# A change to a kernel

A Trainium2 kernel in raw Bass. Each change is traced through the code before it is run; then its result is given, and at the end why.

## The inputs

From the reference program:

~~~python
kernel_name = 'mk_adj_preln_d2_adj_256_10ca76'
~~~

The reference program's inputs, by name, type and shape:

~~~text
x: float32 [8, 2048, 256]
adj: int32 [2048, 2048]
L0_gnn_Wq: float32 [256, 256]
L0_gnn_bq: float32 [256]
L0_gnn_Wk: float32 [256, 256]
L0_gnn_bk: float32 [256]
L0_gnn_Wv: float32 [256, 256]
L0_gnn_bv: float32 [256]
L0_gnn_Wo: float32 [256, 256]
L0_gnn_bo: float32 [256]
L0_gnn_gamma: float32 [256]
L0_gnn_beta: float32 [256]
L1_gnn_W: float32 [4, 256, 64]
L1_gnn_a: float32 [4, 128]
~~~

## The kernel

This version passes the check below. Parts that the changes do not touch are left out, as marked.

~~~python
from contextlib import ExitStack
import concourse.bass as bass
from concourse import mybir
ALU = mybir.AluOpType
ACT = mybir.ActivationFunctionType
AX = mybir.AxisListType
F32 = mybir.dt.float32
F32R = mybir.dt.float32r
BF16 = mybir.dt.bfloat16
I32 = mybir.dt.int32
I8 = mybir.dt.int8
F8 = mybir.dt.float8e4
P = 128
F = 256
FH = F // P
N = 2048
NB = 8
H = 4
D = F // H
PAIRS = H // 2
BLK = N // P
TW = 512
T = N // TW
TB = TW // P
CHUNK = 256
KPC = CHUNK // P
# ... lines 27 to 34 left out
CPH = CH // 2
BSTEPS = T * STEPS
GPH = CPH * PAIRS
GROUPS = BSTEPS // KPC
# ... lines 39 to 43 left out
GAP, GAPG = 18, 9
MASK_AT = 15
STATS_AT = (-32, -25, -18, -11)
H_AT = (-27, -20, -13, -6)
READ_AT, INV_AT, SPLIT_AT = 2, (2, 2, 3, 3), 4
PICKS = ((5, 1), (6, 0), (6, 1), (7, 1), (8, 0), (8, 1), (9, 1), (10, 1))
RES_AT, HB_AT = 1, 4
OUT_AT, STAT2_AT, AGGR2_AT, RSQRT2_AT = 11, 12, 14, (15, 15, 16, 17)
YN_AT, AFFINE_AT = (19, 21), 28
TAILG = GROUPS + AFFINE_AT + 2
XSTATS_AT, RSQRT_AT, TURN_AT = (6, 8, 22, 24), (54, 55, 56, 57), (58, 59, 60, 61)
def ln_moments(dve, link, mv, stats, eps_var, rows, n):
    for j in range(n):
        ins = dve.bn_stats(stats[:, j, :], rows(j))
    link(ins)
    dve.memset(eps_var, 0.0)
    for j in range(n):
        ins = dve.bn_aggr(mv[:, j, :], stats[:, j, :])
    link(ins)
def ln_rsqrt(dve, link, part, y, a, eps_var, mv):
    if part == 0:
        link(dve.tensor_scalar(eps_var, mv[:, :, 1], EPS, None, ALU.add))
        link(dve.tensor_scalar(y.bitcast(I32), eps_var.bitcast(I32), -0.5, MAGIC, ALU.mult, ALU.add))
    else:
        link(dve.scalar_tensor_tensor(out=a, in0=y, scalar=-0.5, in1=y, op0=ALU.mult, op1=ALU.mult))
        link(dve.tensor_tensor(a, a, eps_var, ALU.mult))
        link(dve.scalar_tensor_tensor(out=y, in0=a, scalar=1.5, in1=y, op0=ALU.add, op1=ALU.mult))
def linker(dve, chain, before, part=None):
    count = [0 if part is None else 2 + (2 + 3 * (part - 1) if part else 0)]
    def link(ins):
        count[0] += 1
# ... lines 75 to 81 stand in the diff
        def ps(name, shape, dt=F32):
# ... lines 83 to 97 stand in the diff
        v_sb = sb("v_sb", [P, BLK, F])
        stats = sb("stats", [P, TB, 6])
        mv = sb("mv", [P, BLK, 2])
        var = sb("var", [P, BLK])
# ... lines 102 to 107 left out
        r_f = sb("r_f", [P, TW])
        r_s = sb("r_s", [P, TW], F32R)
        ctxT = sb("ctxT", [P, PAIRS, TW])
        xr = sb("xr", [P, 2, TB, F])
        hy = sb("hy", [P, 2, TB, F])
        st2 = sb("st2", [P, TB, 6])
        mv2 = sb("mv2", [P, TB, 2])
# ... lines 115 to 120 stand in the diff
        psM = ps("psM", [P, TW])
        const_in = sem("const_in")
# ... lines 123 to 126 left out
        ident_done = sem("ident_done")
        consts_done = sem("consts_done")
        pool_chain = sem("pool_chain")
        x_in = [sem(f"x_in{i}") for i in range(T)]
        ln_chain, ln2_chain = sem("ln_chain"), sem("ln2_chain")
        stats_done = sem("stats_done")
        h_done = sem("h_done")
        tr_done = sem("tr_done")
        hT_done = [sem(f"hT_done{c}") for c in range(FH)]
# ... lines 136 to 138 left out
        v_done = sem("v_done")
        qproj_done = sem("qproj_done")
        q_done = sem("q_done")
# ... lines 142 to 153 left out
        norm_done = sem("norm_done")
# ... lines 155 to 159 left out
        y_done = sem("y_done")
        stats2_done = sem("stats2_done")
# ... lines 162 to 167 stand in the diff
        STRIPS, LATE = BLK // 2, 10
        def strip_at(m):
# ... lines 170 to 172 left out
        x1_v = x1.rearrange("b (t j p) f -> b t p j f", p=P, j=TB)
        HALVES = 2 * T
# ... lines 175 to 187 left out
        def tile_at(k, off):
            t, r = divmod(k - off, 2 * GPH)
            return t - 1 if r == 0 and 1 <= t <= T else None
        def picked(k, where):
# ... lines 192 to 200 stand in the diff
            return K_AT[t - 1] + 1 if t else 0
        def tile_of(v, b, t):
            return v[b:b + 1, t:t + 1].rearrange("o q p j f -> (o q p) j f")
        block = ctx.enter_context(nc.Block())
        @block.sync
        def _(sp):
# ... lines 207 to 218 left out
            def load_residual(b, t):
                n = b * T + t
                if n >= 2:
                    sp.wait_ge(o_done, n - 1)
                else:
                    sp.wait_ge(strip_done, (T - 1) * STRIPS)
                sp.dma_start(xr[:, n % 2], tile_of(x_v, b, t)).then_inc(xr_in[n % 2], 16)
            def store(b, t):
# ... lines 227 to 232 stand in the diff
                sp.dma_start(dst, src.rearrange("(c p) n -> p c n", p=P)).then_inc(const_in, 16)
            sp.dma_start(b_q[:, :], bq).then_inc(const_in, 16)
            sp.dma_start(b_k[:, :], bk).then_inc(const_in, 16)
            for dst, src in ((b_v, bv), (b_o, bo), (g_row, gamma), (be_row, beta)):
                sp.dma_start(dst[:, :], src.partition_broadcast(P)).then_inc(const_in, 16)
# ... lines 238 to 243 stand in the diff
                        load_x(1, t)
                load_strip(m)
            load_residual(0, 0)
            load_residual(0, 1)
            for b in range(nb):
                for t in range(T):
# ... lines 250 to 261 stand in the diff
            def chain(ins):
                count[0] += 1
                ins.then_inc(pool_chain, 1)
                pool.wait_ge(pool_chain, count[0])
            chain(pool.memset(ident[:, :], 0.0))
            pool.affine_select(out=ident[:, :], in_=ident[:, :], compare_op=ALU.not_equal, fill=1.0,
                               base=0, pattern=[[-1, P]], channel_multiplier=1).then_inc(ident_done, 1)
# ... lines 269 to 359 left out
        def _(act):
# ... lines 361 to 384 left out
            def follow(b, k):
# ... lines 386 to 410 left out
                for i in range(2):
                    t = tile_at(k, YN_AT[i])
                    if t is not None:
                        n = b * T + t
                        act.wait_ge(stats2_done, n + 1)
                        for j in (2 * i, 2 * i + 1):
                            ins = act.activation(hy[:, n % 2, j, :], hy[:, n % 2, j, :], ACT.Identity,
# ... lines 418 to 423 stand in the diff
                if v in H_AT:
                    turn_h(0, H_AT.index(v))
                prepare(0, v)
                if v == MASK_AT:
                    act.wait_ge(adj_in[1], 16)
                    act.activation(mask[:, 8:16, 0:TW], stage[1], ACT.Copy,
                                   bias=-CLIP_RAW, scale=2 * CLIP_RAW).then_inc(mask_done[1], 1)
            act.wait_ge(mask_done[0], 1)
            act.wait_ge(mask_done[1], 1)
            for b in range(nb):
                for k in groups_of(b):
# ... lines 435 to 438 left out
                    if k < GROUPS:
                        for s in (2 * k, 2 * k + 1):
                            n = b * BSTEPS + s
                            act.wait_ge(clip_done, n + 1)
                            act.activation(e_sb[:, n % ES], e_sb[:, n % ES], ACT.Exp, scale=SCALE).then_inc(exp_done, 1)
                    if b + 1 < nb:
                        if k in TURN_AT:
# ... lines 446 to 451 stand in the diff
            def link(ins):
                count[0] += 1
                ins.then_inc(ln_chain, 1)
                dve.wait_ge(ln_chain, count[0])
# ... lines 456 to 557 left out
            def norm_output(b, k):
# ... lines 559 to 573 left out
                for part in range(4):
                    if tile_at(k, RSQRT2_AT[part]) is not None:
                        ln_rsqrt(dve, link2, part, rs2[:, :], tmp2[:, :], var2[:, :], mv2)
# ... lines 577 to 582 stand in the diff
                first_norms(v)
                prepare(0, v)
                if v == MASK_AT:
                    dve.wait_ge(adj_in[0], 16)
                    dve.tensor_scalar(mask[:, 0:8, 0:TW], stage[0], 2 * CLIP_RAW, -CLIP_RAW,
                                      ALU.mult, ALU.add).then_inc(mask_done[0], 1)
# ... lines 589 to 591 left out
            for b in range(nb):
                for k in groups_of(b):
# ... lines 594 to 604 left out
                        norm_output(bb, kk)
                    if b + 1 < nb:
# ... lines 607 to 612 stand in the diff
                for c in range(FH):
                    ins = pe.matmul(out, left(c), right(c), start=c == 0, stop=c == FH - 1)
                return ins
            def turn(b, t, first):
                pe.wait_ge(h_done, b * T + t + 1)
# ... lines 618 to 625 left out
            def prepare(b, v, first):
                n = b * (T * PAIRS)
                for t in range(T):
# ... lines 629 to 647 left out
                    if 0 <= j < TB // 2:
                        pe.wait_ge(k_done, n + t * PAIRS + j + 1)
                        for a in range(2):
                            nodes = slice((2 * j + a) * P, (2 * j + a + 1) * P)
                            ins = product(psS[:, 1, j, a * F:(a + 1) * F], lambda c: hT[:, t % 2, c, nodes],
                                          lambda c: w_s[:, FH + c, :])
                        ins.then_inc(vproj_done, 1)
            def scores(b, s):
# ... lines 656 to 661 stand in the diff
                if s == 1:
                    pe.wait_ge(v_done, (b + 1) * (BLK // 2))
                for i in range(2):
                    rows = slice(64 * i, 64 * i + 64)
# ... lines 666 to 680 left out
            def denominators(b, ch):
# ... lines 682 to 691 left out
                else:
                    pe.wait_ge(esum_done, q + PAIRS)
# ... lines 694 to 696 left out
                ins.then_inc(sums_done, 1)
            def broadcast(b, half, i):
# ... lines 699 to 704 stand in the diff
                    pe.wait_ge(norm_done, h * GPH + i)
                rows = slice(64 * (i % PAIRS), 64 * (i % PAIRS) + 64)
                pe.matmul(psM[:, :], pick[rows, i, :], r_s[rows, :], start=True, stop=True).then_inc(bcast_done, 1)
            def project(b, k):
                for j in range(2):
                    t = tile_at(k, OUT_AT + j)
                    if t is not None:
                        n = b * T + t
                        if j == 0:
                            pe.wait_ge(ctx_done, b * CTX + ctx_until(2 * GPH * (t + 1) - 1))
                        else:
                            pe.wait_ge(y_done, 2 * n + 1)
                        for a in range(2):
                            col = (2 * j + a) * P
                            for pair in range(PAIRS):
# ... lines 720 to 725 stand in the diff
            for v in range(GAP):
                prepare(0, v, True)
            pe.wait_ge(consts_done, 1)
            for b in range(nb):
                for k in groups_of(b):
# ... lines 731 to 747 left out
                    for bb, kk in alive(b, k):
                        project(bb, kk)
# ... lines 750 to 787 stand in the diff
        def ps(name, shape, dt=F32):
# ... lines 789 to 801 stand in the diff
        var = sb("var1", [P, BLK])
# ... lines 803 to 810 stand in the diff
        mx_p = sb("mx_p", [P, H])
# ... lines 812 to 820 stand in the diff
        rden = sb("rden", [P, 2, TB])
        o_sb = sb("o_sb", [P, BLK, F])
        em = sb("em", [P, 2, TB, F])
        xo = sb("xo", [P, TB, F])
# ... lines 825 to 858 stand in the diff
        mid_done = sem("mid_done")
        xy_done = sem("xy_done")
# ... lines 861 to 875 left out
        out_done = [sem(f"out_done{t}") for t in range(T)]
        x_v = x1.rearrange("b (t j p) f -> b t p j f", p=P, j=TB)
# ... lines 878 to 890 stand in the diff
            return [(b, (s - LN0 - at) // LN_STEP) for b, s in preparing(g)
                    if 0 <= s - LN0 - at < T * LN_STEP and (s - LN0 - at) % LN_STEP == 0]
        block = ctx.enter_context(nc.Block())
        @block.sync
        def _(sp):
# ... lines 896 to 900 left out
            def exchange_max(b):
                sp.wait_ge(mxp_done, b + 1)
                sp.dma_start(mx_d[b].rearrange("(p h) -> p h", h=H), mx_p[:, :]).then_inc(mx_out, 16)
                sp.wait_ge(mx_out, 16 * (b + 1))
                if b >= 1:
                    sp.wait_ge(d_done, b)
                sp.dma_start(mxB[:, :], mx_d[b].partition_broadcast(P)).then_inc(mx_in, 16)
            def store_ei(b):
                sp.wait_ge(eis_done, b + 1)
                for kb in range(BLK):
                    sp.dma_start(ei_d[b, :, kb * P:(kb + 1) * P], eiT[kb * H:(kb + 1) * H, :]).then_inc(ei_out, 16)
# ... lines 912 to 918 left out
            def load_xo(b, t):
                if b or t:
                    sp.wait_ge(fin_done, b * T + t)
                sp.dma_start(xo[:, :, :], tile_of(x_v, b, t)).then_inc(xo_in, 16)
# ... lines 923 to 932 stand in the diff
                for b, s in preparing(g):
                    if s == EJ_W + 1:
# ... lines 935 to 948 left out
        def _(pool):
# ... lines 950 to 961 left out
            def divide(UN):
                b, u = divmod(UN, U)
                hd, t = divmod(u, T)
# ... lines 965 to 968 left out
                pool.tensor_tensor(o_sb[:, blocks, hd * D:(hd + 1) * D], r[:, :, 0, 0:D],
                                   rden[:, UN % 2, :][:, :, None].to_broadcast([P, TB, D]), ALU.mult).then_inc(o_done, 1)
            def finish(b, t):
                rows = slice(TB * t, TB * t + TB)
# ... lines 973 to 982 stand in the diff
                if g % KCH == 3 and 0 <= (g - 7) // 4 < nb * U:
                    divide((g - 7) // 4)
# ... lines 985 to 988 left out
                for b, hd, br in weighed(g, MULT_W):
                    n = b * (2 * H) + 2 * hd + br
                    f = xf[:, br]
# ... lines 992 to 998 stand in the diff
                    n = b * (2 * H) + 2 * hd + br
                    pool.wait_ge(hi_done, n + 1)
                    pool.tensor_tensor(xf[:, br], xf[:, br], xy[:, hd % 2, br, :, 0, :], ALU.subtract).then_inc(rest_done, 1)
        @block.scalar
        def _(act):
            def signs(n, part):
                V, c = divmod(n, KCH)
                b, hd = V // SU, V % SU // TH
# ... lines 1007 to 1025 left out
            for g in range(FIRST, LAST):
                n, part = divmod(g + SIGN_LEAD, 2)
                for b, t in tile_at(g, HT_AT1):
                    act.wait_ge(tr_done, b * T + t + 1)
                    act.activation(hT[:, :, :], psP[:, :, :], ACT.Copy).then_inc(hT_done, 1)
                for i in range(2):
                    for b, t in tile_at(g, COPY_AT1[i]):
                        pair = (b * T + t) * 2 + i
# ... lines 1034 to 1040 stand in the diff
                        act.wait_ge(eiT_done, b + 1)
                        if b:
                            act.wait_ge(ei_out, 16 * BLK * b)
                        act.activation(eiT[:, :], psP[0:BLK * H, 0, 0:P], ACT.Copy).then_inc(eis_done, 1)
                    if s == EXP_W:
                        act.wait_ge(d_done, b + 1)
# ... lines 1047 to 1066 left out
        def _(dve):
            count = [0]
            def chain(ins):
                count[0] += 1
                ins.then_inc(ln_chain, 1)
                dve.wait_ge(ln_chain, count[0])
# ... lines 1073 to 1099 left out
            def low(b, hd, br):
                dve.wait_ge(mid_done, b * (2 * H) + 2 * hd + br + 1)
                mid, lo = (xy[:, hd % 2, br, :, i, :] for i in (1, 2))
                dve.tensor_tensor(lo, xf[:, br], mid, ALU.subtract).then_inc(xy_done, 1)
            def edge_terms(b):
                for i in range(2):
                    dve.wait_ge(wh_done[i], 2 * T * (b + 1))
# ... lines 1107 to 1114 stand in the diff
                dve.wait_ge(mx_in, 16 * (b + 1))
                if b:
                    dve.wait_ge(xf_done, b * (2 * H))
                if b >= 2:
                    dve.wait_ge(o_done, U * (b - 1))
                chain(dve.tensor_reduce(mx[:, :], mxB[:, :].rearrange("p (q h) -> p h q", h=H), AX.X, ALU.max))
                chain(dve.tensor_scalar(cen[:, :], mx[:, :], -SHIFT, None, ALU.add))
                cen_bc = cen[:, None, :].to_broadcast([P, BLK, H])
                dve.tensor_tensor(xq[:, 0], ejb[:, b % 2], cen_bc, ALU.subtract)
# ... lines 1124 to 1145 stand in the diff
                for b, t in tile_at(g, H_AT1):
                    norm(b, t)
                for i in range(2):
                    for b, t in tile_at(g, COPY_AT1[i]):
                        pair = (b * T + t) * 2 + i
# ... lines 1151 to 1157 stand in the diff
                        for part in range(4):
                            ln_rsqrt(dve, chain, part, rs[:, :], tmp[:, :], var[:, :], mv)
# ... lines 1160 to 1181 left out
        def _(pe):
            def work(g):
# ... lines 1184 to 1190 left out
                for j in range(TB):
# ... lines 1192 to 1194 left out
                    for k in range(KC):
                        kb = KC * c + k
                        for br, part in enumerate((pos, neg)):
                            ins = pe.matmul(psA[:, i % BANKS, br * PARTS * XW:(br + 1) * PARTS * XW],
                                            part[:, n % RING, k, tt * TW + j * P:tt * TW + (j + 1) * P],
                                            xy[:, hd % 2, br, kb].rearrange("p c e -> p (c e)"),
                                            start=kb == 0 and br == 0, stop=kb == BLK - 1, skip_group_check=True)
                    if c == KCH - 1:
# ... lines 1203 to 1210 stand in the diff
                for b, t in tile_at(g, TR_AT1):
                    pe.wait_ge(h_done, b * T + t + 1)
                    if t == 0 and b:
                        pe.wait_ge(eis_done, b)
# ... lines 1215 to 1222 left out
                for i in range(2):
                    for b, t in tile_at(g, WH_AT1[i]):
# ... lines 1225 to 1229 left out
                        for k in range(2):
                            nodes = slice((2 * i + k) * P, (2 * i + k + 1) * P)
# ... lines 1232 to 1235 left out
                for b, s in preparing(g):
                    if s == EIT_W:
                        pe.wait_ge(ei_done, b + 1)
                        for k in range(2):
                            pe.wait_ge(wh_done[k], 2 * T * (b + 1))
                        pe.transpose(psP[0:BLK * H, 0, 0:P], eis[:, :, :].rearrange("p k h -> p (k h)"), ident[:, :])\
# ... lines 1242 to 1250 stand in the diff
    from concourse.bass_utils import run_bass_kernel_spmd
    given = {k: np.asarray(v) for k, v in inputs.items()}
# ... lines 1253 to 1265 left out
        args.append(nc.dram_tensor(name, v.shape, mybir.dt.from_np(v.dtype), kind="ExternalInput").ap())
# ... lines 1267 to 1270 left out
~~~

## The check

Each version is built for the chip and then run in the instruction-level simulator with its race detector on. The run must end, and the outputs must be finite and agree with the reference within bounds. A version can fail by a data race, a semaphore race, a deadlock, NaN or inf, wrong values, a read of memory that it has not written, or a refusal by the build. The simulator fills memory that was never written with NaN and refuses most reads of bytes that still belong to an earlier tile.

## Change 1, to the kernel above

~~~diff
--- before.py
+++ after.py
@@ -75,7 +75,74 @@
         ins.then_inc(chain, 1)
         dve.wait_ge(chain, before + count[0])
     return link
-def layer0(nc, mask, x, adjT, wqT, wkT, wvT, woT, bq, bk, bv, bo, gamma, beta, x1, nb):
+W1 = D + 2
+XW = D + 1
+PARTS = 3
+KC = 4
+KCH = BLK // KC
+TT = 2
+TH = T // TT
+SW = TT * TW
+SU = H * TH
+U = SU * TT
+SLOTS = U * KCH
+RING = 2 * KCH
+BANKS = 6
+ALPHA = 0.2
+SHIFT = 60.0
+EDGE = 0x40
+SIGN_LEAD = 10
+MASK_LEAD = 8
+LN0, LN_STEP = -8, 12
+H_AT1, TR_AT1, HT_AT1, WH_AT1, COPY_AT1 = 1, 3, 5, (7, 11), (9, 13)
+RS_W = 41
+EJ_W = 42
+EIT_W, EIC_W = 43, 44
+CEN_W, EXP_W, XQV_W = 46, 47, 48
+MULT_W = (48, 1, 14, 30)
+HI_W = (51, 3, 18, 34)
+REST_W = (52, 4, 19, 35)
+MID_W = (54, 6, 21, 37)
+LO_W = (55, 7, 22, 38)
+ELU_W = tuple(SLOTS - 6 + KCH * t for t in range(T))
+PREP_FROM = -20
+GAPX = 8
+NORM1_AT, TURN1_AT, WH1_AT = (6, 10, 14, 18), (18, 19, 23, 27), (19, 23, 27, 31)
+RS1_AT, EJ1_AT, EIT1_AT, CEN1_AT, EXP1_AT, XQV1_AT = (6, 7, 8, 9), 22, 35, 38, 40, 41
+WALL_AT = 2
+class Between:
+    def __init__(self, nc, ctx, nb):
+        def sb(name, shape, dt=F32):
+            return ctx.enter_context(nc.sbuf_tensor(name, shape, dt))
+        def sem(name):
+            return ctx.enter_context(nc.semaphore(name))
+        self.mask = sb("mask", [P, BLK, N], I8)
+        self.ident = sb("ident", [P, P])
+        self.w_all = sb("w_all", [P, FH, H, W1])
+        self.wh0 = sb("wh0", [P, BLK, H, W1])
+        self.ejb = sb("ejb", [P, 2, BLK, H])
+        self.xq = sb("xq", [P, 2, BLK, H])
+        self.xqv = sb("xqv", [P, 2, BLK, H])
+        self.cq = sb("cq", [P, 2, 2, BLK, H])
+        self.ei_d = nc.dram_tensor("ei_between", [nb, H, N], F32).ap()
+        self.mx_d = nc.dram_tensor("max_between", [nb, P * H], F32).ap()
+        self.x_in = [sem(f"x1_in{i}") for i in range(2)]
+        self.h_done = sem("h1_done")
+        self.tr_done = sem("tr1_done")
+        self.hT_done = sem("hT1_done")
+        self.wh_proj = sem("wh_proj")
+        self.wh_done = [sem(f"wh_done{i}") for i in range(2)]
+        self.ei_done = sem("ei_done")
+        self.mxp_done = sem("mxp_done")
+        self.mx_out = sem("mx_out")
+        self.mx_in = sem("mx_in")
+        self.eiT_done = sem("eiT_done")
+        self.eis_done = sem("eis_done")
+        self.ei_out = sem("ei_out")
+        self.d_done = sem("d_done")
+        self.q_done = sem("q1_done")
+        self.xqv_done = sem("xqv_done")
+def layer0(nc, two, x, adjT, wqT, wkT, wvT, woT, bq, bk, bv, bo, gamma, beta, w, a1, a2, x1, nb):
     with ExitStack() as ctx:
         def sb(name, shape, dt=F32):
             return ctx.enter_context(nc.sbuf_tensor(name, shape, dt))
@@ -83,15 +150,15 @@
             return ctx.enter_context(nc.psum_tensor(name, shape, dt))
         def sem(name):
             return ctx.enter_context(nc.semaphore(name))
+        mask, ident, w_all, wh, ejb, xq, xqv, cq = (two.mask, two.ident, two.w_all, two.wh0, two.ejb, two.xq, two.xqv, two.cq)
         w_s = sb("w_s", [P, 3 * FH, F])
         w_o = sb("w_o", [P, FH, F])
         b_q, b_k = sb("b_q", [P, PAIRS]), sb("b_k", [P, PAIRS])
         b_v, b_o, g_row, be_row = (sb(n, [P, F]) for n in ("b_v", "b_o", "g_row", "be_row"))
-        ident = sb("ident", [P, P])
         hot = sb("hot", [P, CPH, 32])
         lo_rows = sb("lo_rows", [P, 1])
         pick = sb("pick", [P, GPH, P], F32R)
-        xin = sb("xin", [P, T, TB, F])
+        xin = wh[:, :, :, :].rearrange("p k h e -> p (k h e)")[:, 0:BLK * F].rearrange("p (t j f) -> p t j f", t=T, j=TB)
         hT = sb("hT", [P, 2, FH, TW])
         qT = sb("qT", [P, PAIRS, N])
         kT = sb("kT", [P, PAIRS, N])
@@ -115,6 +182,15 @@
         rs2, nmr2 = sb("rs2", [P, TB]), sb("nmr2", [P, TB])
         tmp2 = sb("tmp2", [P, TB])
         var2 = sb("var2", [P, TB])
+        edge = sb("edge", [P, 4], I8)
+        mv1 = sb("mv_ahead", [P, BLK, 2])
+        rs1, tmp1, var1 = (sb(n, [P, BLK]) for n in ("rs_ahead", "tmp_ahead", "var_ahead"))
+        eis = sb("eis_ahead", [P, BLK, H])
+        mx_p, mx, cen = (sb(n, [P, H]) for n in ("mxp_ahead", "mx_ahead", "cen_ahead"))
+        mxB, eiT = hT[:, 0, 0, :], hT[0:BLK * H, 0, 1, 0:P]
+        adj_w, edge_w = mask[:, :, :].bitcast(I32), edge[:, :].bitcast(I32)
+        a_rows = r_f[:, :].rearrange("p (i h d) -> p i h d", i=2, h=H)
+        wa = ctxT[:, 1, 0:F].rearrange("p (h d) -> p h d", h=H)
         psS = ps("psS", [P, 2, 2, TW])
         psN = ps("psN", [P, PAIRS, TW])
         psD = ps("psD", [P, TW])
@@ -162,6 +238,13 @@
         yn_done = sem("yn_done")
         o_done = sem("o_done")
         x1_out = [sem(f"x1_out{i}") for i in range(2)]
+        w_in, w_chain = sem("w_in"), sem("w_chain")
+        edge_done = sem("edge_done")
+        x1_in, h1_done, tr1_done, hT1_done = two.x_in, two.h_done, two.tr_done, two.hT_done
+        wh_proj, wh_done, ei_done, mxp_done, mx_out, mx_in = (two.wh_proj, two.wh_done, two.ei_done, two.mxp_done,
+                                                             two.mx_out, two.mx_in)
+        eiT_done, eis_done, ei_out, d_done, q1_done, xqv_done = (two.eiT_done, two.eis_done, two.ei_out, two.d_done,
+                                                                two.q_done, two.xqv_done)
         stage = [e_sb[:, 0:4, :, :].rearrange("p s a w -> p (s a) w").bitcast(I32), num[:, 0:8, :].bitcast(I32)]
         adj_v = adjT.rearrange("(k p) n -> p k n", p=P)
         strip = [xr[:, i].rearrange("p j f -> p (j f)").bitcast(I32).rearrange("p (k w) -> p k w", k=2) for i in range(2)]
@@ -192,9 +275,12 @@
             return [(half_at(k, off), i) for i, (off, at) in enumerate(PICKS)
                     if at == where and half_at(k, off) is not None]
         def alive(b, k):
-            return [(b, k)] + ([(b - 1, k + GROUPS + GAPG)] if b and k + GROUPS + GAPG < TAILG else [])
+            before = k + GROUPS + gap(b - 1)
+            return [(b, k)] + ([(b - 1, before)] if b and before < TAILG else [])
+        def gap(b):
+            return GAPG + (GAPX if b == nb - 2 else 0)
         def groups_of(b):
-            return range(GROUPS + GAPG if b + 1 < nb else TAILG)
+            return range(GROUPS + gap(b) if b + 1 < nb else TAILG)
         def turned(t):
             return psN if t else psS[:, 0]
         def turned_at(t):
@@ -227,6 +313,15 @@
                 n = b * T + t
                 sp.wait_ge(o_done, n + 1)
                 sp.dma_start(tile_of(x1_v, b, t), hy[:, n % 2]).then_inc(x1_out[n % 2], 16)
+            def exchange_max():
+                sp.wait_ge(mxp_done, 1)
+                sp.dma_start(two.mx_d[0].rearrange("(p h) -> p h", h=H), mx_p[:, :]).then_inc(mx_out, 16)
+                sp.wait_ge(mx_out, 16)
+                sp.dma_start(mxB, two.mx_d[0].partition_broadcast(P)).then_inc(mx_in, 16)
+            def store_ei():
+                sp.wait_ge(eis_done, 1)
+                for kb in range(BLK):
+                    sp.dma_start(two.ei_d[0, :, kb * P:(kb + 1) * P], eiT[kb * H:(kb + 1) * H, :]).then_inc(ei_out, 16)
             load_x(0, 0)
             load_x(0, 1)
             for dst, src in ((w_s[:, 0:2], wkT), (w_s[:, 2:4], wvT), (w_s[:, 4:6], wqT), (w_o[:, :, :], woT)):
@@ -238,6 +333,10 @@
             load_x(0, 2)
             load_x(0, 3)
             load_adjacency()
+            for c in range(FH):
+                sp.dma_start(w_all[:, c, :, 0:D], w[c * P:(c + 1) * P, :, :]).then_inc(w_in, 16)
+            sp.dma_start(a_rows[:, 0], a1.partition_broadcast(P)).then_inc(w_in, 16)
+            sp.dma_start(a_rows[:, 1], a2.partition_broadcast(P)).then_inc(w_in, 16)
             for m in range((T - 1) * STRIPS):
                 if m == (T - 1) * STRIPS - LATE and nb > 1:
                     for t in range(T):
@@ -250,12 +349,24 @@
                     if t == T - 2 and b + 2 < nb:
                         for u in range(T):
                             load_x(b + 2, u)
+                    if t == T - 2 and b + 2 == nb:
+                        for i in range(2):
+                            sp.wait_ge(x1_out[i], T // 2 * 16)
+                        for u in range(T):
+                            sp.wait_ge(tr_done, (nb - 1) * T + u + 1)
+                            if u >= 2:
+                                sp.wait_ge(h1_done, u - 1)
+                            sp.dma_start(xin[:, u], tile_of(x1_v, 0, u)).then_inc(x1_in[u % 2], 16)
+                    if t == 0 and b + 1 == nb:
+                        exchange_max()
+                        store_ei()
                     store(b, t)
                     n = b * T + t + 2
                     if n < nb * T:
                         load_residual(n // T, n % T)
             for i in range(2):
                 sp.wait_ge(x1_out[i], nb * T // 2 * 16)
+            sp.wait_ge(ei_out, 16 * BLK)
         @block.gpsimd
         def _(pool):
             count = [0]
@@ -418,6 +529,26 @@
                                                  bias=nmr2[:, j:j + 1], scale=rs2[:, j:j + 1])
                         if i:
                             ins.then_inc(yn_done, 1)
+            def second_layer(v):
+                for t in range(T):
+                    if v == TURN1_AT[t] + (1 if t else 0):
+                        act.wait_ge(tr1_done, t + 1)
+                        act.activation(hT[:, t % 2], psN[:, :, :], ACT.Copy).then_inc(hT1_done, 1)
+                    for i in range(2):
+                        if v == WH1_AT[t] + 1 + i:
+                            act.wait_ge(wh_proj, 2 * t + i + 1)
+                            act.activation(wh[:, TB * t + 2 * i].rearrange("p h e -> p (h e)"),
+                                           psS[:, i, 0, 0:H * W1], ACT.Copy).then_inc(wh_done[0], 1)
+            def second_layer_terms(k):
+                if k == EIT1_AT:
+                    act.wait_ge(eiT_done, 1)
+                    act.activation(eiT, psM[0:BLK * H, 0:P], ACT.Copy).then_inc(eis_done, 1)
+                if k == EXP1_AT:
+                    act.wait_ge(d_done, 1)
+                    act.activation(xq[:, 1], xq[:, 0], ACT.Exp, scale=ALPHA)
+                    act.activation(xq[:, 0], xq[:, 0], ACT.Exp)
+                    act.activation(cq[:, 0, 0], cq[:, 0, 0], ACT.Exp, scale=1.0 - ALPHA)
+                    act.activation(cq[:, 0, 1], cq[:, 0, 1], ACT.Exp, scale=ALPHA - 1.0).then_inc(q1_done, 1)
             for v in range(-STEPS, GAP):
                 if v == K_AT[0]:
                     act.wait_ge(const_in, 16 * NCONST)
@@ -446,6 +577,10 @@
                             turn_h(b + 1, TURN_AT.index(k))
                         for v in (2 * (k - GROUPS), 2 * (k - GROUPS) + 1):
                             prepare(b + 1, v)
+                            if b + 2 == nb:
+                                second_layer(v)
+                    else:
+                        second_layer_terms(k)
         @block.vector
         def _(dve):
             count, count2 = [0], [0]
@@ -577,6 +712,54 @@
                         if part == 3:
                             dve.scalar_tensor_tensor(out=nmr2[:, :], in0=mv2[:, :, 0], scalar=-1.0, in1=rs2[:, :],
                                                      op0=ALU.mult, op1=ALU.mult).then_inc(stats2_done, 1)
+            def weights():
+                dve.wait_ge(w_in, 64)
+                wlink = linker(dve, w_chain, 0)
+                for c in range(FH):
+                    for part in range(2):
+                        wlink(dve.tensor_tensor(wa, w_all[:, c, :, 0:D], a_rows[:, part], ALU.mult))
+                        wlink(dve.tensor_reduce(w_all[:, c, :, D + part], wa, AX.X, ALU.add))
+            def second_layer(v):
+                for t in range(T):
+                    if v == NORM1_AT[t]:
+                        dve.wait_ge(x1_in[t % 2], 16 * (t // 2 + 1))
+                        ln_moments(dve, link, mv1[:, TB * t:TB * t + TB], stats, tmp1[:, 0:TB], lambda j: xin[:, t, j, :], TB)
+                        for j in range(TB):
+                            ins = dve.tensor_scalar(xin[:, t, j, :], xin[:, t, j, :], mv1[:, TB * t + j, 0:1], 0.0,
+                                                    ALU.subtract, ALU.max)
+                        ins.then_inc(h1_done, 1)
+                    for i in range(2):
+                        if v == WH1_AT[t] + 1 + i:
+                            dve.wait_ge(wh_proj, 2 * t + i + 1)
+                            dve.tensor_copy(wh[:, TB * t + 2 * i + 1].rearrange("p h e -> p (h e)"),
+                                            psS[:, i, 1, 0:H * W1]).then_inc(wh_done[1], 1)
+            def second_layer_terms(k):
+                if k in RS1_AT:
+                    ln_rsqrt(dve, link, RS1_AT.index(k), rs1[:, :], tmp1[:, :], var1[:, :], mv1)
+                if k == EJ1_AT:
+                    dve.wait_ge(wh_done[0], 2 * T)
+                    rows = rs1[:, :, None].to_broadcast([P, BLK, H])
+                    dve.tensor_tensor(eis[:, :, :], wh[:, :, :, D], rows, ALU.mult).then_inc(ei_done, 1)
+                    link(dve.tensor_tensor(ejb[:, 0], wh[:, :, :, D + 1], rows, ALU.mult))
+                    dve.tensor_reduce(mx_p[:, :], ejb[:, 0].rearrange("p k h -> p h k"), AX.X, ALU.max).then_inc(mxp_done, 1)
+                if k == CEN1_AT:
+                    dve.wait_ge(mx_in, 16)
+                    link(dve.tensor_reduce(mx[:, :], mxB.rearrange("p (q h) -> p h q", h=H), AX.X, ALU.max))
+                    link(dve.tensor_scalar(cen[:, :], mx[:, :], -SHIFT, None, ALU.add))
+                    cen_bc = cen[:, None, :].to_broadcast([P, BLK, H])
+                    dve.tensor_tensor(xq[:, 0], ejb[:, 0], cen_bc, ALU.subtract)
+                    link(dve.tensor_tensor(cq[:, 0, 1], eis[:, :, :], cen_bc, ALU.add))
+                    link(dve.tensor_scalar(cq[:, 0, 0], cq[:, 0, 1], 0.0, None, ALU.min))
+                    dve.tensor_scalar(cq[:, 0, 1], cq[:, 0, 1], 0.0, None, ALU.max).then_inc(d_done, 1)
+                if k == XQV1_AT:
+                    dve.wait_ge(q1_done, 1)
+                    dve.tensor_tensor(xqv[:, :, :, :], xq[:, :, :, :],
+                                      rs1[:, None, :, None].to_broadcast([P, 2, BLK, H]), ALU.mult).then_inc(xqv_done, 1)
+            def one_bit_masks():
+                dve.wait_ge(edge_done, 1)
+                for k in range(0, BLK, 4):
+                    dve.tensor_tensor(adj_w[:, k:k + 4], adj_w[:, k:k + 4],
+                                      edge_w[:, :, None].to_broadcast([P, 4, N // 4]), ALU.bitwise_and)
             for v in range(-STEPS, GAP):
                 if v == K_AT[0]:
                     dve.wait_ge(const_in, 16 * NCONST)
@@ -607,6 +790,14 @@
                         next_norms(b + 1, k)
                         for v in (2 * (k - GROUPS), 2 * (k - GROUPS) + 1):
                             prepare(b + 1, v)
+                            if b + 2 == nb:
+                                second_layer(v)
+                    else:
+                        second_layer_terms(k)
+                    if b == 0 and k == WALL_AT:
+                        weights()
+            dve.memset(edge[:, :], EDGE).then_inc(edge_done, 1)
+            one_bit_masks()
         @block.tensor
         def _(pe):
             def product(out, left, right):
@@ -656,6 +847,9 @@
                 t, (kb, pair) = s // STEPS, place(s)
                 if s >= 2:
                     pe.wait_ge(clip_done, b * BSTEPS + s - 1)
+                if s == 0 and b == nb - 1:
+                    for i in range(2):
+                        pe.wait_ge(wh_done[i], 2 * T)
                 if s == 0:
                     pe.wait_ge(k_done, (b + 1) * (T * PAIRS))
                     pe.wait_ge(q_done, (b + 1) * (T * PAIRS))
@@ -699,6 +893,8 @@
                 h = b * HALVES + half
                 if i == 0:
                     pe.wait_ge(r_done, h + 1)
+                if i == 0 and b == nb - 1 and B_OF_HALF[half] > EIT1_AT >= B_OF_HALF[half] - GPH:
+                    pe.wait_ge(eis_done, 1)
                 if i == 0 and h >= 2 and h % 2 == 0:
                     pe.wait_ge(y_done, h)
                 elif h or i:
@@ -720,6 +916,38 @@
                                 ins = pe.matmul(psM[:, a * F:(a + 1) * F], ctxT[:, pair, col:col + P],
                                                 w_o[:, pair, :], start=pair == 0, stop=pair == PAIRS - 1)
                         ins.then_inc(oproj_done, 1)
+            B_OF_HALF = [GPH * (half + 1) + PICKS[0][0] for half in range(HALVES)]
+            def second_layer(v):
+                for t in range(T):
+                    for i in range(2):
+                        if v == WH1_AT[t] + i:
+                            if i == 0:
+                                pe.wait_ge(hT1_done, t + 1)
+                            if t:
+                                for k in range(2):
+                                    pe.wait_ge(wh_done[k], 2 * (t - 1) + i + 1)
+                            elif i:
+                                pe.wait_ge(v_done, nb * (BLK // 2))
+                            else:
+                                pe.wait_ge(q_done, nb * (T * PAIRS))
+                            for k in range(2):
+                                nodes = slice((2 * i + k) * P, (2 * i + k + 1) * P)
+                                ins = product(psS[:, i, k, 0:H * W1], lambda c: hT[:, t % 2, c, nodes],
+                                              lambda c: w_all[:, c].rearrange("p h e -> p (h e)"))
+                            ins.then_inc(wh_proj, 1)
+                for t in range(T):
+                    if v == TURN1_AT[t]:
+                        pe.wait_ge(h1_done, t + 1)
+                        for c in range(FH):
+                            for j in range(TB):
+                                ins = pe.transpose(psN[:, c, j * P:(j + 1) * P], xin[:, t, j, c * P:(c + 1) * P], ident[:, :])
+                        ins.then_inc(tr1_done, 1)
+            def second_layer_terms(k):
+                if k == EIT1_AT:
+                    pe.wait_ge(ei_done, 1)
+                    pe.wait_ge(norm_done, (nb - 1) * GROUPS + EIT1_AT // GPH * GPH - GPH)
+                    pe.transpose(psM[0:BLK * H, 0:P], eis[:, :, :].rearrange("p k h -> p (k h)"), ident[:, :])\
+                      .then_inc(eiT_done, 1)
             pe.wait_ge(ident_done, 1)
             turn(0, 0, True)
             pe.wait_ge(const_in, 16 * NCONST)
@@ -750,38 +978,11 @@
                     if b + 1 < nb:
                         for v in (2 * (k - GROUPS), 2 * (k - GROUPS) + 1):
                             prepare(b + 1, v, False)
-W1 = D + 2
-XW = D + 1
-PARTS = 3
-KC = 4
-KCH = BLK // KC
-TT = 2
-TH = T // TT
-SW = TT * TW
-SU = H * TH
-U = SU * TT
-SLOTS = U * KCH
-RING = 2 * KCH
-BANKS = 6
-ALPHA = 0.2
-SHIFT = 60.0
-EDGE = 0x40
-SIGN_LEAD = 10
-MASK_LEAD = 8
-LN0, LN_STEP = -8, 12
-H_AT1, TR_AT1, HT_AT1, WH_AT1, COPY_AT1 = 1, 3, 5, (7, 11), (9, 13)
-RS_W = 41
-EJ_W = 42
-EIT_W, EIC_W = 43, 44
-CEN_W, EXP_W, XQV_W = 46, 47, 48
-MULT_W = (48, 1, 14, 30)
-HI_W = (51, 3, 18, 34)
-REST_W = (52, 4, 19, 35)
-MID_W = (54, 6, 21, 37)
-LO_W = (55, 7, 22, 38)
-ELU_W = tuple(SLOTS - 6 + KCH * t for t in range(T))
-PREP_FROM = -20
-def layer1(nc, mask, x1, w, a1, a2, out, nb):
+                            if b + 2 == nb:
+                                second_layer(v)
+                    else:
+                        second_layer_terms(k)
+def layer1(nc, two, x1, out, nb):
     with ExitStack() as ctx:
         def sb(name, shape, dt=F32):
             return ctx.enter_context(nc.sbuf_tensor(name, shape, dt))
@@ -789,13 +990,10 @@
             return ctx.enter_context(nc.psum_tensor(name, shape, dt))
         def sem(name):
             return ctx.enter_context(nc.semaphore(name))
-        ei_d = nc.dram_tensor("ei_between", [nb, H, N], F32).ap()
-        mx_d = nc.dram_tensor("max_between", [nb, P * H], F32).ap()
+        mask, ident, w_all, ejb, xq, xqv, cq = two.mask, two.ident, two.w_all, two.ejb, two.xq, two.xqv, two.cq
+        ei_d, mx_d = two.ei_d, two.mx_d
         ring_s = sb("ring_s", [P, RING, KC, SW], I8)
         ring_p = sb("ring_p", [P, RING, KC, SW], I8)
-        edge = sb("edge", [P, 4], I8)
-        w_all = sb("w_all", [P, FH, H, W1])
-        ident = sb("ident1", [P, P])
         xin = sb("xin1", [P, 2, TB, F])
         stats = sb("stats1", [P, TB, 6])
         mv = sb("mv1", [P, BLK, 2])
@@ -803,8 +1001,7 @@
         rs = sb("rs1", [P, BLK])
         tmp = sb("tmp1", [P, BLK])
         hT = sb("hT1", [P, FH, TW])
-        wh = sb("wh", [P, 2, BLK, H, W1])
-        ejb = sb("ejb", [P, 2, BLK, H])
+        whs = (two.wh0, sb("wh1", [P, BLK, H, W1]))
         eis = sb("eis", [P, BLK, H])
         eiT = sb("eiT", [BLK * H, P])
         eiB = sb("eiB", [P, 2, SW])
@@ -812,9 +1009,6 @@
         mxB = sb("mxB", [P, P * H])
         mx = sb("mx", [P, H])
         cen = sb("cen", [P, H])
-        xq = sb("xq", [P, 2, BLK, H])
-        xqv = sb("xqv", [P, 2, BLK, H])
-        cq = sb("cq", [P, 2, 2, BLK, H])
         xf = sb("xf", [P, 2, BLK, XW])
         xy = sb("xy", [P, 2, 2, BLK, PARTS, XW], BF16)
         red = sb("red", [P, 2, TB, 2, XW])
@@ -825,34 +1019,27 @@
         pos, neg = ring_p[:, :, :, :].bitcast(F8), ring_s[:, :, :, :].bitcast(F8)
         pos_w, neg_w = ring_p[:, :, :, :].bitcast(I32), ring_s[:, :, :, :].bitcast(I32)
         adj_w = mask[:, :, :].bitcast(I32)
-        edge_w = edge[:, :].bitcast(I32)
         psP = ps("psP", [P, 2, TW])
         psA = ps("psA", [P, BANKS, TW])
-        const_in = sem("const1_in")
-        edge_done = sem("edge_done")
-        adj_done = sem("adj1_done")
-        ident_done = sem("ident1_done")
-        w_chain = sem("w1_chain")
-        w_done = sem("w1_done")
-        x_in = [sem(f"x1_in{i}") for i in range(2)]
+        x_in = two.x_in
         ln_chain = sem("ln1_chain")
-        h_done = sem("h1_done")
-        tr_done = sem("tr1_done")
-        hT_done = sem("hT1_done")
-        wh_proj = sem("wh_proj")
-        wh_done = [sem(f"wh_done{i}") for i in range(2)]
-        ei_done = sem("ei_done")
-        mxp_done = sem("mxp_done")
-        mx_out = sem("mx_out")
-        mx_in = sem("mx_in")
+        h_done = two.h_done
+        tr_done = two.tr_done
+        hT_done = two.hT_done
+        wh_proj = two.wh_proj
+        wh_done = two.wh_done
+        ei_done = two.ei_done
+        mxp_done = two.mxp_done
+        mx_out = two.mx_out
+        mx_in = two.mx_in
         mx_chain = sem("mx_chain")
-        eiT_done = sem("eiT_done")
-        eis_done = sem("eis_done")
-        ei_out = sem("ei_out")
+        eiT_done = two.eiT_done
+        eis_done = two.eis_done
+        ei_out = two.ei_out
         ei_in = [sem(f"ei_in{i}") for i in range(2)]
-        d_done = sem("d_done")
-        q_done = sem("q_done")
-        xqv_done = sem("xqv_done")
+        d_done = two.d_done
+        q_done = two.q_done
+        xqv_done = two.xqv_done
         xf_done = sem("xf_done")
         hi_done = sem("hi1_done")
         rest_done = sem("rest_done")
@@ -878,13 +1065,13 @@
         out_v = out.rearrange("b (t j p) f -> b t p j f", p=P, j=TB)
         def tile_of(v, b, t):
             return v[b:b + 1, t:t + 1].rearrange("o q p j f -> (o q p) j f")
-        FIRST, LAST = PREP_FROM - SLOTS, nb * SLOTS + 24
+        FIRST, LAST = MULT_W[0] - SLOTS - 1, nb * SLOTS + 24
         def preparing(g):
-            return [(b, g - SLOTS * (b - 1)) for b in range(nb) if PREP_FROM <= g - SLOTS * (b - 1) < SLOTS]
+            return [(b, g - SLOTS * (b - 1)) for b in range(1, nb) if PREP_FROM <= g - SLOTS * (b - 1) < SLOTS]
         def own(g):
             return [(b, g - SLOTS * b) for b in range(nb) if 0 <= g - SLOTS * b < SLOTS + 24]
         def weighed(g, at):
-            found = [(b, 0, s - at[0]) for b, s in preparing(g)]
+            found = [(b, 0, s - at[0]) for b, s in [(0, g + SLOTS)] + preparing(g)]
             found += [(b, hd, s - at[hd]) for b, s in own(g) for hd in range(1, H)]
             return [(b, hd, br) for b, hd, br in found if br in (0, 1)]
         def tile_at(g, at):
@@ -923,10 +1110,6 @@
             def store(b, t):
                 sp.wait_ge(fin_done, b * T + t + 1)
                 sp.dma_start(tile_of(out_v, b, t), o_sb[:, TB * t:TB * t + TB, :]).then_inc(out_done[t], 16)
-            for c in range(FH):
-                sp.dma_start(w_all[:, c, :, 0:D], w[c * P:(c + 1) * P, :, :]).then_inc(const_in, 16)
-            sp.dma_start(xf[:, 0, 0:H, 0:D], a1.partition_broadcast(P)).then_inc(const_in, 16)
-            sp.dma_start(xf[:, 0, H:2 * H, 0:D], a2.partition_broadcast(P)).then_inc(const_in, 16)
             for g in range(FIRST, LAST):
                 for b, t in tile_at(g, -6):
                     load_x(b, t)
@@ -973,10 +1156,6 @@
                 pool.wait_ge(elu_done, b * T + t + 1)
                 pool.wait_ge(xo_in, 16 * (b * T + t + 1))
                 pool.tensor_tensor(o_sb[:, rows, :], em[:, t % 2], xo[:, :, :], ALU.add).then_inc(fin_done, 1)
-            pool.memset(ident[:, :], 0.0).then_inc(ident_done, 1)
-            pool.wait_ge(ident_done, 1)
-            pool.affine_select(out=ident[:, :], in_=ident[:, :], compare_op=ALU.not_equal, fill=1.0,
-                               base=0, pattern=[[-1, P]], channel_multiplier=1).then_inc(ident_done, 1)
             for g in range(FIRST, LAST):
                 if g % KCH == 0 and 0 <= (g - 4) // 4 < nb * U:
                     mix((g - 4) // 4)
@@ -992,7 +1171,7 @@
                     pool.wait_ge(xqv_done, b + 1)
                     if n >= 2:
                         pool.wait_ge(xy_done, n - 1)
-                    pool.tensor_tensor(f[:, :, 0:D], wh[:, b % 2, :, hd, 0:D],
+                    pool.tensor_tensor(f[:, :, 0:D], whs[b % 2][:, :, hd, 0:D],
                                        xqv[:, br, :, hd][:, :, None].to_broadcast([P, BLK, D]), ALU.mult)
                     pool.tensor_copy(f[:, :, D:XW], xq[:, br, :, hd][:, :, None]).then_inc(xf_done, 1)
                 for b, hd, br in weighed(g, REST_W):
@@ -1034,7 +1213,7 @@
                         act.wait_ge(wh_proj, pair + 1)
                         if t == 0 and i == 0 and b >= 2:
                             act.wait_ge(xf_done, (b - 1) * (2 * H))
-                        act.activation(wh[:, b % 2, TB * t + 2 * i].rearrange("p h e -> p (h e)"),
+                        act.activation(whs[b % 2][:, TB * t + 2 * i].rearrange("p h e -> p (h e)"),
                                        psP[:, 0, 0:H * W1], ACT.Copy).then_inc(wh_done[0], 1)
                 for b, s in preparing(g):
                     if s == EIC_W:
@@ -1107,8 +1286,8 @@
                 if b >= 2:
                     dve.wait_ge(sign_done, SU * KCH * (b - 1))
                 rows = rs[:, :, None].to_broadcast([P, BLK, H])
-                dve.tensor_tensor(eis[:, :, :], wh[:, b % 2, :, :, D], rows, ALU.mult).then_inc(ei_done, 1)
-                chain(dve.tensor_tensor(ejb[:, b % 2], wh[:, b % 2, :, :, D + 1], rows, ALU.mult))
+                dve.tensor_tensor(eis[:, :, :], whs[b % 2][:, :, :, D], rows, ALU.mult).then_inc(ei_done, 1)
+                chain(dve.tensor_tensor(ejb[:, b % 2], whs[b % 2][:, :, :, D + 1], rows, ALU.mult))
                 dve.wait_ge(ei_done, b + 1)
                 dve.tensor_reduce(mx_p[:, :], ejb[:, b % 2].rearrange("p k h -> p h k"), AX.X, ALU.max).then_inc(mxp_done, 1)
             def centre(b):
@@ -1124,22 +1303,6 @@
                 chain(dve.tensor_tensor(cq[:, b % 2, 1], eis[:, :, :], cen_bc, ALU.add))
                 chain(dve.tensor_scalar(cq[:, b % 2, 0], cq[:, b % 2, 1], 0.0, None, ALU.min))
                 dve.tensor_scalar(cq[:, b % 2, 1], cq[:, b % 2, 1], 0.0, None, ALU.max).then_inc(d_done, 1)
-            dve.memset(edge[:, :], EDGE).then_inc(edge_done, 1)
-            dve.wait_ge(edge_done, 1)
-            for k in range(0, BLK, 4):
-                ins = dve.tensor_tensor(adj_w[:, k:k + 4], adj_w[:, k:k + 4],
-                                        edge_w[:, :, None].to_broadcast([P, 4, N // 4]), ALU.bitwise_and)
-            ins.then_inc(adj_done, 1)
-            dve.wait_ge(const_in, 64)
-            link = linker(dve, w_chain, 0)
-            for c in range(FH):
-                for part in range(2):
-                    link(dve.tensor_tensor(xf[:, 1, 0:H, 0:D], w_all[:, c, :, 0:D],
-                                           xf[:, 0, part * H:part * H + H, 0:D], ALU.mult))
-                    ins = dve.tensor_reduce(w_all[:, c, :, D + part], xf[:, 1, 0:H, 0:D], AX.X, ALU.add)
-                    link(ins)
-            dve.wait_ge(adj_done, 1)
-            dve.memset(var[:, :], 0.0).then_inc(w_done, 1)
             for g in range(FIRST, LAST):
                 if g % 2 == 0 and 0 <= (g + MASK_LEAD) // 2 < nb * SU * KCH:
                     piece((g + MASK_LEAD) // 2)
@@ -1151,7 +1314,7 @@
                         dve.wait_ge(wh_proj, pair + 1)
                         if t == 0 and i == 0 and b >= 2:
                             dve.wait_ge(xf_done, (b - 1) * (2 * H))
-                        dve.tensor_copy(wh[:, b % 2, TB * t + 2 * i + 1].rearrange("p h e -> p (h e)"),
+                        dve.tensor_copy(whs[b % 2][:, TB * t + 2 * i + 1].rearrange("p h e -> p (h e)"),
                                         psP[:, 1, 0:H * W1]).then_inc(wh_done[1], 1)
                 for b, s in preparing(g):
                     if s == RS_W:
@@ -1203,8 +1366,6 @@
                         ins.then_inc(acc_done, 1)
                 if tt == 1 and c < KCH - 1:
                     ins.then_inc(piece_free, 1)
-            pe.wait_ge(ident_done, 2)
-            pe.wait_ge(w_done, 1)
             for g in range(FIRST, LAST):
                 if 0 <= g < nb * SLOTS:
                     work(g)
@@ -1242,9 +1403,10 @@
                           .then_inc(eiT_done, 1)
 def build(nc, x, adjT, wqT, wkT, wvT, woT, bq, bk, bv, bo, gamma, beta, w, a1, a2, out):
     x1 = nc.dram_tensor("x_between", [NB, N, F], F32).ap()
-    with nc.sbuf_tensor("mask", [P, BLK, N], I8) as mask:
-        layer0(nc, mask, x, adjT, wqT, wkT, wvT, woT, bq, bk, bv, bo, gamma, beta, x1, NB)
-        layer1(nc, mask, x1, w, a1, a2, out, NB)
+    with ExitStack() as ctx:
+        two = Between(nc, ctx, NB)
+        layer0(nc, two, x, adjT, wqT, wkT, wvT, woT, bq, bk, bv, bo, gamma, beta, w, a1, a2, x1, NB)
+        layer1(nc, two, x1, out, NB)
 def kernel(**inputs):
     import numpy as np
     import concourse.bacc as bacc
~~~

### Trace

1. Hunks in order.
 - The layer-1 constants move up. `GAPX = 8` and the `*1_AT` tables are new. `Between` owns mask, ident, w_all, wh0, ejb, xq, xqv, cq, two DRAM tensors and the shared semaphores.
 - `layer0`: `xin` becomes a view of `wh0`. `a_rows` views `r_f`, `wa` views `ctxT[:, 1]`, and `mxB`/`eiT` view `hT`. Small `_ahead` tensors are added.
 - `gap(b)` stretches batch nb-2 to 64+17 groups; `alive` and `groups_of` follow.
 - SP: `w_in` loads, x1 reload into `xin`, `exchange_max`, `store_ei`, and a final `ei_out` wait.
 - ACT, DVE and PE: `second_layer(v)`, `second_layer_terms(k)`; DVE also `weights()` and `one_bit_masks()`. PE gains waits in `scores` and `broadcast`.
 - `layer1`: setup removed, batch 0 preparation removed, `FIRST` changed, `wh` becomes `whs`.

2. Sizes. `wh0` is 16·4·66 = 4224 fp32 per partition. `xin` takes the first 4096, which reshapes to 4·4·256. `mxB` is 512 = P·H elements, `a_rows` is 2·4·64 = 512, `wa` is 4·64 = 256. All fit. The new layer-0 bytes are about 512 + 2112 + 2560 + 632, near 5.8 KB; the total cannot be formed because `e_sb` and `num` are declared in left-out lines. Layer 1 stays the same except for a few bytes less.

3. Weights. Four DMAs increment `w_in`, giving 64, and DVE waits for 64, so no partial count can satisfy it. `weights()` runs at b=0, k=2. The first half closes at k≥8, so real uses of `r_f` and `ctxT` come later, and DVE's `clip_done` chain orders them. Each product and reduce is linked through `w_chain`. Whether a left-out line initialises `r_f` is not visible. PE reads `w_all` after `hT1_done`, which follows `h1_done` on DVE, which follows the links. Closed.

4. Does the x1 reload overwrite live data? At b=6, t=2, SP waits for both `x1_out` at 32. Stores alternate by n%2, so batch 0 gives 32 on each. Later stores share the semaphore; are the increments mixed? `hy` has two slots and SP has already waited `o_done` up to 26; a slot is refilled only after its store, but that writer's wait is left out. Tile u waits `tr_done` ≥ 28+u+1, so batch 7's tile has been transposed. u=2 waits `h1_done` ≥ 1 and u=3 waits ≥ 2, so each `x1_in[i]` has one DMA in flight. DVE waits 16, 16, 32, 32. Closed.

5. Does SP stall something there? It sits before store(6,2). `h1_done`=2 comes at v=10, k=69; the affine of (6,2) comes at k=48+28=76. The residual for n=27 and store(6,1) are already issued, so output (6,3) at k=75 has its slot and data. No cycle.

6. `wh` writes over `xin`. Block kb covers 264·kb to 264·(kb+1); tile t of `xin` covers 1024t to 1024(t+1).
 - t=0, i=1 writes 528..1056, touching tile 1 up to element 1056. PE turns tile 1 at v=19, before its product at v=20 that raises `wh_proj` to 2. TensorE matmuls complete in program order, as the Trainium skill's TensorE page states.
 - t=1, i=1 writes up to 2112, touching tile 2: turned at v=23, product at v=24.
 - t=2, i=1 writes up to 3168, touching tile 3: turned at 27, product at 28.
 - i=0 writes stay below the next tile: 528, 1584, 2640. t=3 has nothing behind it.
 Closed on every trip.

7. PSUM in the gap. Turn 0 at v=18 writes `psN`; turn 1 at v=19 comes after product (0,0), which waits `hT1_done` ≥ 1. Turns 2 and 3 at 23 and 27 follow products waiting for 2 and 3. `psS[:, i]` reuse waits both `wh_done` at 2(t-1)+i+1. First use waits `q_done` for i=0 and `v_done` for i=1; V's own projection sits in `psS[:, 1]` and already waited `k_done`. ACT reads bank [i,0], DVE bank [i,1]: different banks. `hT` slot 0 is rewritten for t=2 after `tr1_done` 3, behind product (0,1). Closed.

8. Does the work fit in the gap? The last v is 2·(80-64)+1 = 33; the last copy is 31+1+1 = 33. PE's `scores(7,0)` then waits both `wh_done` ≥ 8, which is the full count. A look-ahead call would be in the left-out lines; the call site is not shown. `alive`: batch 7 k=0 gives 81, continuing from 80; k=11 gives 92, the affine of (6,3), and 93 is the last below `TAILG` 94. No group is skipped.

9. `psM` at k=35. The last broadcast of half 2 is at 24+10 = 34; the wait is 7·64+32-8 = 472 = 448+24, precisely all eight norms of halves 0 to 2. Projection of tile 0 was at 27 and 28 and is covered by the half-2 `y_done` wait. Half 3 broadcasts at 37; `37 > 35 >= 29` makes it wait `eis_done`. Halves 2 and 4 give false, correctly. Closed.

10. Terms. EJ at 22 waits only `wh_done[0]`; the odd blocks are DVE's own copies. Is this a same-engine stale read? The skill's Vector page warns that DRAIN is no fence, but the eleven `link` waits of k=6..9 lie between, on later instructions. `ejb` is linked before the max; `cen`, `mx` and `cq` are linked; `eis` and `rs1` have waits behind them. `mxB` lands in `hT` slot 0 after `mxp_done`, behind all products. `eiT` is written behind `eiT_done`. Closed.

11. SP at (7,0). It holds until `eis_done` at k=35; store(7,0) needs k=45 anyway. Residual 29 was issued after (6,3) at k=12; residual 30 is issued after k=45 and needed at 49. `mx_in` is issued before `store_ei`, so CEN at 38 is not held. No cycle. `ei_out` reaches 16·16 and SP waits for it.

12. End masks. `edge_done` orders the memset. The ANDs have no completion increment, while `piece` reads the mask in the next block. The block boundary is the same one on which the old code let layer 1 rewrite a mask that layer 0 was reading, and reuse layer 0's memory without other waits; its barrier is library behaviour not printed. DVE's last layer-0 statistics depend on all attention reads, so the WAR side closes.

13. Layer 1 counts. Shared semaphores carry one batch: `wh_proj` 8, `wh_done` 8 each, `tr_done` 4, `d_done` 1, `x_in` 32 each. Waits of form b·T+t+1 or 16·(b+1) for b=1 continue exactly. `FIRST` = 48-64-1 = -17; the first load for b=1 is at s=-14, included. Batch 0 weighing uses s=g+64: MULT at g=-16, -15, LO at -9, -8, all before work at 0. Signs start at g=-10. Removed `ident_done`, `w_done` and `const_in` waits go with removed writers. Whether the `ei_in` load of batch 0 hangs on `preparing(g)` is in left-out lines; that stays open.

14. Weighing. No printed line gives a race, missing producer or cycle. The riskiest access is the `wh` copy into the `xin` bytes of the following tile; it is closed by `wh_proj` being raised behind that tile's transposes on PE. What remains open is space in layer 0, the block boundary for the masked bytes, and left-out schedule lines. The forecast is that the version passes.

Verdict before the run: it passes the check (chance of passing: 77 in 100).

### Result

The version passed the check. It also gave the right result on a Trainium2 chip.

## Why change 1 passed

A near version failed with a semaphore race:

~~~text
SemaphoreRace: DVE (I-15497) waits for semaphore $100 x1_in0 >= 16, which can be met by SP (I-285) (incremented it to 16) and also by SP (I-289) (incremented it to 32): on hardware the wait may pass after either.
~~~

From that version to this one:

~~~diff
--- before.py
+++ after.py
@@ -355,4 +355,6 @@
                         for u in range(T):
                             sp.wait_ge(tr_done, (nb - 1) * T + u + 1)
+                            if u >= 2:
+                                sp.wait_ge(h1_done, u - 1)
                             sp.dma_start(xin[:, u], tile_of(x1_v, 0, u)).then_inc(x1_in[u % 2], 16)
                     if t == 0 and b + 1 == nb:
~~~

The easiest place to break is the x1 reload. SP issues four tile loads into `xin`, but they share two semaphores through `x1_in[u % 2]`, so tiles 0 and 2 both raise `x1_in0`. DVE waits `16 * (t // 2 + 1)`, which is 16 for tile 0 and 32 for tile 2.

Without the two added lines, tile 2's load is gated only by `tr_done` and by the `x1_out` waits before the loop. Nothing then orders its increment after DVE's wait for 16, or after the increment of tile 0's load that this wait counts. The near version's message says exactly this: `x1_in0 >= 16` can be met by I-285 and by I-289, likely the loads of u=0 and u=2.

The rule applied comes from the message. The Trainium skill's DMA page gives the hardware reason: up to 16 engines finish independently, so two DMAs in flight on one semaphore can fill the count before the first has landed.

Now `if u >= 2: sp.wait_ge(h1_done, u - 1)` holds tile 2 until `h1_done` is 1 and tile 3 until it is 2. DVE raises `h1_done` only after passing the wait for the tile two earlier, so each semaphore has one load in flight. The extra wait closes no cycle: tiles 0 and 1 are issued before it and do not depend on it.

The trace in hindsight. The forecast was right. Step 4 decided it: it recounts to one load in flight per `x1_in[i]`, with waits 16, 16, 32, 32, and step 5 shows that SP's new wait can be met. Step 14 nevertheless named the `wh` copy as the riskiest access. One number is off: step 2's "632" for the small `_ahead` and `edge` tensors is 628 (128 + 192 + 256 + 48 + 4); the total stays near 5.8 KB. Steps 2, 3, 4, 8, 12 and 13 left points on lines not printed or on the block boundary. The build settles space. The simulator run found no fault in the early use of `r_f`, the `hy` reuse, the look-ahead call, the unsignalled mask ANDs at the boundary, or the first `ei_in` load. The separate chip run gave the right result.

To carry over. When a change issues several DMA loads ahead on alternating semaphores and the consumer waits for them one at a time, check for each semaphore that the next load waits for something the consumer signals only after passing its wait for the previous load, or for the previous load's own completion; a wait that frees the destination from an earlier use, as `tr_done` does here, need not give either order.
